# A change to a kernel

A Trainium2 kernel in raw Bass. Each change is traced through the code before it is run; then its result is given, and at the end why.

## The inputs

From the reference program:

~~~python
kernel_name = 'mk_xattn_ffn_d2_seqx_r4_b95a49'
~~~

The reference program's inputs, by name, type and shape:

~~~text
x: float32 [4, 512, 512]
ctx_512: float32 [4, 512, 128]
mask_SxS2_bk1: bool [512, 512]
mask_BxS2_bf0: bool [4, 512]
L0_xattn_Wq: float32 [128, 128]
L0_xattn_bq: float32 [128]
L0_xattn_Wk: float32 [128, 128]
L0_xattn_bk: float32 [128]
L0_ffn_w_gate: float32 [1408, 512]
L0_ffn_w_up: float32 [1408, 512]
L0_ffn_w_down: float32 [512, 1408]
L0_ffn_up_reorder_index: int32 [512]
L0_ffn_down_reorder_index: int32 [1408]
L1_xattn_Wq: float32 [2048, 512]
L1_xattn_w_kc_q: float32 [16, 128, 384]
L1_xattn_w_kc_kv: float32 [16, 128, 128]
L1_xattn_W_qr: float32 [16, 384, 64]
L1_xattn_W_kr: float32 [16, 128, 64]
L1_xattn_Wo: float32 [512, 2048]
L1_ffn_Wr: float32 [32, 512]
L1_ffn_U: float32 [32, 512, 16]
L1_ffn_V: float32 [32, 16, 512]
L1_ffn_attr: float32 [32, 32]
L1_ffn_Wa: float32 [1, 32]
~~~

## The kernel

This version passes the check below. Parts that the changes do not touch are left out, as marked.

~~~python
from contextlib import ExitStack
import numpy as np
import concourse.bass as bass
from concourse import mybir
P = 128
B, S, D = 4, 512, 512
T = B * S
NT = T // P
TPB = S // P
KC = D // P
DC = 128
FF = 1408
FC = FF // P
H = 16
HP = H // 2
R = 64
CQ = 384
QC = CQ // P
NP_ = B * HP
# ... lines 20 to 26 stand in the diff
U32 = mybir.dt.uint32
I32 = mybir.dt.int32
# ... lines 29 to 31 left out
AX_X = mybir.AxisListType.X
HEAD_WEIGHTS = (("cqT", QC * P), ("wqr", QC * R), ("wq", D), ("wkv", DC), ("woT", D))
HEAD_WIDTH = sum(width for _, width in HEAD_WEIGHTS)
MID_WIDTH = sum(width for _, width in HEAD_WEIGHTS[:3])
def ring(ctx, nc):
    def sb(name, shape, dt=F32):
        return ctx.enter_context(nc.sbuf_tensor(name, shape, dt))
    def ps(name, shape, dt=F32):
        return ctx.enter_context(nc.psum_tensor(name, shape, dt))
    def sem(name):
        return ctx.enter_context(nc.semaphore(name))
    return sb, ps, sem
# ... lines 44 to 49 left out
def after(eng, sem, value):
    if not isinstance(value, int) or value > 0:
        eng.wait_ge(sem, value)
# ... lines 53 to 56 left out
def stage_masked_attention(nc, sem, d, x_res, mean, rstd, ident, tok, w_in):
    with ExitStack() as ctx:
        sb, ps, _ = ring(ctx, nc)
        ctxT = sb("a_ctxT", [P, T])
        wT = sb("a_wT", [P, 2, P])
# ... lines 62 to 70 stand in the diff
        m_half = sb("a_mhalf", [P, NT])
        qT = sb("a_qT", [P, S])
        kT = sb("a_kT", [P, B, S])
# ... lines 74 to 76 left out
        xn = sb("a_xn", [P, 2, S])
        z = sb("a_z", [P, 2, S])
        prob = sb("a_prob", [P, 2, S])
        nmax = sb("a_nmax", [P, 2])
        rsum = sb("a_rsum", [P, 2])
        rinv = sb("a_rinv", [P, 2])
# ... lines 83 to 88 stand in the diff
        halves = sem("a_halves")
# ... lines 90 to 96 stand in the diff
        q_ready = sem("a_q_ready")
# ... lines 98 to 104 stand in the diff
        x_done = sem("a_x_done")
        shifts = sem("a_shifts")
        tok_means = sem("a_tok_means")
        tok_squares = sem("a_tok_squares")
        id_zero = sem("a_id_zero")
        SCALE = float(DC) ** -0.5
        block = ctx.enter_context(nc.Block())
        @block.sync
        def _(sp):
# ... lines 114 to 119 left out
            for b in range(B):
                sp.dma_start(x_res[:, TPB * b:TPB * (b + 1), :], x_rows[:, TPB * b:TPB * (b + 1), :]).then_inc(x_loaded[b], 16)
                if b == 0:
                    sp.dma_start(mask8[:], d["attn_mask"].rearrange("(t p) l -> p t l", p=P)).then_inc(m_loaded, 16)
                    sp.dma_start(pad8[:], d["pad_mask"].rearrange("(o b) l -> o b l", o=1).broadcast_to([P, B, S])).then_inc(m_loaded, 16)
            sp.dma_start(w_in["idx"][:], d["down_idx"].rearrange("(c p) -> p c", p=P), allow_slow_non_contiguous=True).then_inc(w_in["idx_loaded"], 16)
            sp.dma_start(w_in["raw_d"][:], d["L0_ffn_w_down"].rearrange("(c p) k -> p c k", p=P)).then_inc(w_in["down_loaded"], 16)
        @block.gpsimd
        def _(pool):
            pool.memset(ident[:], 0.0).then_inc(id_zero, 1)
            pool.memset(m_half[:], -0.5).then_inc(halves, 1)
            pool.wait_ge(id_zero, 1)
            pool.affine_select(out=ident[:], in_=ident[:], compare_op=ALU.not_equal, fill=1.0, base=0,
                               pattern=[[-1, P]], channel_multiplier=1).then_inc(id_zero, 1)
            pool.wait_ge(halves, 1)
            for b in range(B):
                tiles = slice(TPB * b, TPB * (b + 1))
                pool.wait_ge(stats_done, (2 * TPB + 2) * (b + 1))
# ... lines 138 to 147 stand in the diff
                pool.tensor_scalar(tok["neg_mean"][:, tiles], tok["sum"][:, tiles], -1.0 / D, 0.0, ALU.mult, ALU.add).then_inc(tok_means, 1)
# ... lines 149 to 156 stand in the diff
                        pool.indirect_dma_start(w_in["raw"][:, row, :], None, d[w],
                                                bass.IndirectOffsetOnAxis(ap=w_in["idx"][:, c:c + 1], axis=0)).then_inc(w_in["gathered"], 16)
                if n % TPB == 2:
                    token_means(n // TPB - 1)
            token_means(B - 1)
        @block.tensor
        def _(pe):
# ... lines 164 to 169 stand in the diff
                    n = b * TPB + t
                    if t == 0:
                        pe.wait_ge(k_ready, b + 1)
                    after(pe, z_scaled, n - 1)
# ... lines 174 to 184 stand in the diff
        def _(act):
            def keep_queries(b):
                act.wait_ge(q_mm, b + 1)
                after(act, score_mm, b * TPB)
                act.activation(qT[:], ps_q[:], ACT.Identity, bias=bias_qk[:, 0:1]).then_inc(q_ready, 1)
# ... lines 190 to 196 stand in the diff
            for b in range(B):
                act.wait_ge(k_mm, b + 1)
                act.activation(kT[:, b, :], ps_k[:, b % 2, :], ACT.Identity, bias=bias_qk[:, 1:2]).then_inc(k_ready, 1)
# ... lines 200 to 205 stand in the diff
                act.activation(xn[:, n % 2, :], x_res[:, n, :], ACT.Identity, bias=shift[:, n:n + 1], scale=rstd[:, n:n + 1]).then_inc(xn_done, 1)
            def square(n):
                act.wait_ge(tok_means, n // TPB + 1)
                after(act, tok_squares, n)
                act.activation(unread[:], x_res[:, n, :], ACT.Square, bias=tok["neg_mean"][:, n:n + 1], accum_out=tok["sq"][:, n:n + 1]).then_inc(tok_squares, 1)
# ... lines 211 to 221 left out
        def _(dve):
            def statistics(b):
                first = (2 * TPB + 2) * b
# ... lines 225 to 230 left out
                dve.wait_ge(stats_done, first + 2 * TPB)
                tiles = slice(TPB * b, TPB * (b + 1))
                dve.tensor_scalar(var_eps[:, tiles], mv[:, tiles, 1], LN_EPS, None, ALU.add).then_inc(stats_done, 1)
                dve.tensor_scalar(neg_mean[:, tiles], mv[:, tiles, 0], -1.0, None, ALU.mult).then_inc(stats_done, 1)
            def update(n, s):
# ... lines 236 to 238 left out
                dve.scalar_tensor_tensor(x_res[:, n, :], prob[:, s, :], rinv[:, s:s + 1], x_res[:, n, :],
                                         ALU.mult, ALU.add, accum_out=tok["sum"][:, n:n + 1]).then_inc(x_done, 1)
            def tile(n, t, b):
                s = t % 2
# ... lines 243 to 254 stand in the diff
                statistics(b)
            for n in range(NT):
# ... lines 257 to 262 left out
def stage_quantize(nc, sem, d, scr, x_res, rstd, tok, w_guT, w_dT, scale_rows, ident_b, qT, out_scale, w_in):
    N = 2 * FC
    with ExitStack() as ctx:
        sb, ps, _ = ring(ctx, nc)
        raw, raw_d, gathered, down_loaded = w_in["raw"], w_in["raw_d"], w_in["gathered"], w_in["down_loaded"]
        top = sb("w_top", [P, N + KC])
        scale = sb("w_scale", [P, N + KC])
# ... lines 270 to 278 stand in the diff
        m_half = sb("w_mhalf", [P, NT])
        tok_top = sb("w_toktop", [P, NT])
# ... lines 281 to 295 stand in the diff
        squared = sem("w_squared")
        var_done = sem("w_var_done")
# ... lines 298 to 300 left out
        scales = sem("w_scales")
        scaleT_mm = sem("w_scaleT_mm")
        scaleT_done = sem("w_scaleT_done")
# ... lines 304 to 308 left out
        scaled = sem("w_scaled")
        shifted = sem("w_shifted")
# ... lines 311 to 318 stand in the diff
        a_hi = sem("w_a_hi")
        a_lo = sem("w_a_lo")
        a_stored = sem("w_a_stored")
        b_mm = sem("w_b_mm")
        b_hi = sem("w_b_hi")
        b_lo = sem("w_b_lo")
# ... lines 325 to 344 stand in the diff
            return (kind["seen"] + c) % 2
        def keeps(done, h):
# ... lines 347 to 354 stand in the diff
            ins.then_inc(kept[keeper(kind, c)], 1)
        block = ctx.enter_context(nc.Block())
# ... lines 357 to 373 stand in the diff
                    sp.wait_ge(a_lo, k // 2 + 1)
                    sp.dma_start(scr["a"][k // 2], a_parts[:].rearrange("p a c h r -> p (a c h r)").bitcast(F32)).then_inc(a_stored, 16)
                if k == H - 4:
                    sp.wait_ge(scaleT_done, 1)
                    sp.dma_start(scale_dram, scaleT[:]).then_inc(scale_stored, 16)
                if k == H - 3:
                    sp.wait_ge(scale_stored, 16)
                    sp.dma_start(scale_rows[:], scale_dram.rearrange("(o c) p -> o (c p)", o=1).broadcast_to([P, (N + KC) * P])).then_inc(rows_loaded, 16)
            sp.wait_ge(rows_loaded, 16)
            sp.wait_ge(b_stored, 16 * H)
            sp.wait_ge(a_stored, 16 * HP)
        @block.gpsimd
        def _(pool):
# ... lines 387 to 393 left out
            for n in range(NT):
                pool.wait_ge(scaled, n + 1)
                pool.tensor_scalar(raw[:, n, :], x_res[:, n, :], neg_mean[:, n:n + 1], 1.0, ALU.add, ALU.mult).then_inc(centred, 1)
            pool.wait_ge(halves, 1)
            pool.wait_ge(var_done, 1)
            pool.tensor_tensor(rstd[:], var_eps[:], m_half[:], ALU.pow).then_inc(rstd_done, 1)
        @block.scalar
        def _(act):
            def scale_chunk(kind, c):
                if kind is WEIGHTS:
                    act.wait_ge(scales, 3 + 3 * sum(c >= first for first, _ in TOPS[1:]))
                    src, by, at = raw[:, c, :], inv, c
# ... lines 406 to 412 stand in the diff
            def square(n):
                after(act, squared, n - (NT - SQUARE_LAG))
# ... lines 415 to 439 stand in the diff
            for kind in KINDS:
                if kind is TOKENS:
                    act.wait_ge(tok_scales, 3)
                if kind is DOWN:
                    act.wait_ge(scales, 12)
                scale_chunk(kind, 0)
                for c in range(kind["chunks"] + LAG + 1):
                    if has(kind, c + 1):
                        scale_chunk(kind, c + 1)
                    if has(kind, c):
                        heads(kind["seen"] + c)
                    if kind is TOKENS and c == 4:
                        keep_scales()
                    k = c - LAG
                    if has(kind, k) and keeper(kind, k) == 0:
                        act.wait_ge(turned, kind["seen"] + k + 1)
                        keep_chunk(kind, k, lambda out, src: act.activation(out, src, ACT.Copy))
# ... lines 457 to 489 stand in the diff
                    free = kind["seen"] + max(0, c - kind["slots"] + 1)
# ... lines 491 to 499 stand in the diff
            def make_scales(rows, g):
                dve.wait_ge(maxima, g + 1)
                dve.tensor_scalar(scale[:, rows], top[:, rows], 1.0 / FP8_MAX, None, ALU.mult).then_inc(scales, 1)
                dve.wait_ge(scales, 3 * g + 1)
                dve.reciprocal(inv[:, 0, rows], scale[:, rows]).then_inc(scales, 1)
                dve.wait_ge(scales, 3 * g + 2)
                dve.tensor_scalar(inv[:, 1, rows], inv[:, 0, rows], ROUNDER, None, ALU.mult).then_inc(scales, 1)
            def weight_tops(g):
                first, last = TOPS[g]
                dve.tensor_reduce(top[:, first:last], raw[:, first:last, :], AX_X, ALU.max, apply_absolute_value=True).then_inc(maxima, 1)
                make_scales(slice(first, last), g)
            def down_tops():
                dve.wait_ge(down_loaded, 16)
                dve.tensor_reduce(top[:, N:], raw_d[:], AX_X, ALU.max, apply_absolute_value=True).then_inc(maxima, 1)
                make_scales(slice(N, N + KC), 3)
            def token_tops(h):
                tiles = slice(h * NT // 2, (h + 1) * NT // 2)
                dve.wait_ge(centred, (h + 1) * NT // 2)
# ... lines 518 to 531 stand in the diff
            def shift_chunk(kind, c):
                cols = columns(kind, c)
                dve.wait_ge(scaled, kind["seen"] + c + 1)
                dve.wait_ge(sized, kind["seen"] + c + 1)
                dve.scalar_tensor_tensor(v[:, cols], big[:, cols], SUBNORMAL_ROUNDER, v[:, cols], ALU.max, ALU.add).then_inc(shifted, 1)
            def round_chunk(kind, c):
                cols = columns(kind, c)
                dve.wait_ge(shifted, kind["seen"] + c + 1)
                behind(dve, turned, kind, c)
                dve.scalar_tensor_tensor(q[:, cols], big[:, cols], SUBNORMAL_ROUNDER, v[:, cols], ALU.max, ALU.subtract).then_inc(rounded, 1)
# ... lines 542 to 575 left out
def stage_quantized_gated(nc, sem, d, x_res, w_guT, w_dT, scale_rows, ident_b, qT, out_scale, x_out, x_stored, load_next):
    with ExitStack() as ctx:
        sb, ps, _ = ring(ctx, nc)
        gate = sb("g_gate", [P, 3, FF])
        up = sb("g_up", [P, 2, FF])
        big = sb("g_big", [P, 2, FF], BF16)
# ... lines 582 to 588 left out
        ps_t = ps("g_pst", [P, 1024], BF16)
# ... lines 590 to 738 left out
        "raw_d": sb("w_rawd", [P, KC, FF]),
# ... lines 740 to 749 left out
def head_buffers(sb, sem):
    return {
        "kv": sb("p_kv", [P, NT, DC]),
        "cos": sb("p_cos", [P, TPB, DC]),
        "sin": sb("p_sin", [P, TPB, DC]),
# ... lines 755 to 757 left out
def load_heads(sp, d, h_in):
# ... lines 759 to 765 stand in the diff
        rot = sb("p_rot", [P, TPB, DC])
        kvs = sb("p_kvs", [P, 2, TPB, DC], F32R)
        kvTs = sb("p_kvTs", [P, 2, S], F32R)
        kr_raw = sb("p_krraw", [P, HP, P])
        kr = sb("p_kr", [P, HP, 2, P], F32R)
        xn = sb("p_xn", [P, 2, D])
# ... lines 772 to 776 left out
        ps_t = ps("p_pst", [P, 2, 512])
# ... lines 778 to 800 left out
        def _(sp):
            xT_dram = scr["xT"].rearrange("b p (c a t n) -> b t p c a n", c=KC, a=2, t=TPB)
            sp.dma_start(kr_raw[:], d["kr_pairs"].rearrange("h p n -> p h n")).then_inc(kr_loaded, 16)
            for n in range(NT):
# ... lines 805 to 807 left out
                if n % TPB == 2:
                    b = n // TPB
                    sp.wait_ge(kv_lo, b + 1)
                    sp.dma_start(scr["kv"][b], kvs[:].rearrange("p a t c -> p (a t c)").bitcast(F32)).then_inc(kv_stored, 16)
                    sp.wait_ge(kvT_lo, b + 1)
                    sp.dma_start(scr["kvT"][b], kvTs[:].rearrange("p a l -> p (a l)").bitcast(F32)).then_inc(kvT_stored, 16)
# ... lines 814 to 820 stand in the diff
            sp.wait_ge(kr_stored, 16)
# ... lines 822 to 824 left out
        def _(pool):
            pool.memset(m_half[:], -0.5).then_inc(halves, 1)
            pool.wait_ge(kv_loaded, 48)
            for b in range(B):
                rows = kv[:, TPB * b:TPB * (b + 1), :]
                after(pool, rope_done, 4 * b)
                pool.tensor_tensor(rot[:, :, :DC // 2], rows[:, :, DC // 2:], sin[:, :, :DC // 2], ALU.mult).then_inc(rope_done, 1)
                pool.tensor_tensor(rot[:, :, DC // 2:], rows[:, :, :DC // 2], sin[:, :, DC // 2:], ALU.mult).then_inc(rope_done, 1)
# ... lines 833 to 874 left out
        def _(dve):
            def statistics(b):
                first = (2 * TPB + 2) * b
# ... lines 878 to 894 left out
            for n in range(NT + 1):
                if n < NT:
                    normalize(n)
                if n >= 1:
                    m = n - 1
                    dve.wait_ge(x_hi, m + 1)
                    dve.tensor_tensor(xT[:, m % 4, :, 1, :], ps_t[:, m % 2, :].rearrange("p (c n) -> p c n", n=P),
                                      xT[:, m % 4, :, 0, :].bitcast(F32), ALU.subtract).then_inc(x_lo, 1)
                    if m % TPB == 2:
                        b = m // TPB
                        dve.wait_ge(kv_hi, b + 1)
                        dve.tensor_tensor(kvs[:, 1], kv[:, TPB * b:TPB * (b + 1), :], kvs[:, 0].bitcast(F32), ALU.subtract).then_inc(kv_lo, 1)
                        dve.wait_ge(kvT_hi, b + 1)
                        dve.tensor_tensor(kvTs[:, 1, :], ps_k[:], kvTs[:, 0, :].bitcast(F32), ALU.subtract).then_inc(kvT_lo, 1)
                    if m == TPB:
                        dve.wait_ge(kr_hi, 1)
# ... lines 911 to 922 stand in the diff
        kvT = sb("l_kvT", [P, 2, S], F32R)
        kv = sb("l_kv", [P, 2, TPB, DC], F32R)
        q_st = sb("l_qst", [P, 2, 2, S], F32R)
        k_pair = sb("l_kpair", [P, 2, S], F32R)
        k_st = sb("l_kst", [P, 2, 2, 2, S], F32R)
        prob = sb("l_prob", [P, 4, S])
        pT = sb("l_pT", [P, 2, 2, TPB, S], F32R)
        cT = sb("l_cT", [P, HEADS, 2, S], F32R)
        acc = sb("l_acc", [P, TPB, D])
        nmax = sb("l_nmax", [P, 4])
        rsum = sb("l_rsum", [P, 4])
        rinv = sb("l_rinv", [P, 4])
        ps_s = ps("l_pss", [P, 2, S])
        ps_p = ps("l_psp", [P, 2, S])
        ps_qk = ps("l_psqk", [P, S])
        ps_c = ps("l_psc", [P, 2, S])
        ps_o = ps("l_pso", [P, D])
        w_loaded = [sem(f"l_w_loaded{s}") for s in range(2)]
        xT_loaded = [sem(f"l_xT_loaded{c}") for c in range(KC)]
# ... lines 942 to 947 stand in the diff
        k_mm = sem("l_k_mm")
# ... lines 949 to 954 left out
        max_done = sem("l_max_done")
# ... lines 956 to 997 left out
        block = ctx.enter_context(nc.Block())
        @block.sync
        def _(sp):
            def load_pair(slot, h):
                sp.dma_start(flat(a_w[:, slot]), one(scr["a"], h)).then_inc(w_loaded[slot], 16)
# ... lines 1003 to 1008 stand in the diff
                    for half in range(2):
                        sp.dma_start(k_st[half * R:(half + 1) * R, slot, h].rearrange("p a n -> p (a n)").bitcast(F32),
                                     k_pair[h * R:(h + 1) * R].rearrange("p a n -> p (a n)").bitcast(F32)).then_inc(k_moved[slot], 16)
            def load_tokens(b):
                for c in range(KC):
                    sp.dma_start(flat(xT[:, c]), one(scr["xT"], b)[:, c * 2 * S:(c + 1) * 2 * S]).then_inc(xT_loaded[c], 16)
            def load_keys(b):
                sp.dma_start(flat(kvT), one(scr["kvT"], b)).then_inc(kvT_loaded, 16)
            x2 = scr["x2"].rearrange("(b t p) c -> b t p c", b=B, p=P)
            x3 = x_out.rearrange("(b t p) c -> b t p c", b=B, p=P)
# ... lines 1019 to 1027 left out
            def batch(b, first=False, last=False):
                for p in range(HP):
                    g = HP * b + p
                    if not (first and p == 0):
                        move_keys(g, p % 2)
                    if p == HP - 1 and not last:
                        sp.wait_ge(k_mm, HP * (b + 1))
                        load_keys(b + 1)
# ... lines 1036 to 1041 stand in the diff
                    if not first and p == 1:
                        for c in range(TPB):
                            sp.wait_ge(pv_mm, TPB * H * b - (TPB - 1 - c))
                            load_values(b, c)
                    if not first and p in (2, 3):
                        for t in (2 * p - 4, 2 * p - 3):
                            swap(b, t)
            def swap(b, t):
                sp.wait_ge(added, (4 * b - 1) * TPB + t + 1)
                sp.dma_start(one(x3, b - 1)[t], acc[:, t, :]).then_inc(acc_stored[t], 16)
# ... lines 1052 to 1070 left out
        def _(pe):
# ... lines 1072 to 1086 left out
            def unit(n, j):
# ... lines 1088 to 1106 left out
                if (at := lagged(n, j, PV_LAG)) is not None:
                    c = at % 4
                    g = HEADS * n + at // 4
                    slot = (at // 4) % 2
# ... lines 1111 to 1119 left out
                if (at := out_step(n, j)) is not None:
# ... lines 1121 to 1129 left out
                    for k, x, y in products[4 * (step - 1):4 * step] if step else ():
                        slot = (QUAD * quad + k) % HEADS
# ... lines 1132 to 1136 left out
                if (np := next_pair(n, j)) is not None:
                    p, slot = np
# ... lines 1139 to 1195 left out
        def _(dve):
# ... lines 1197 to 1212 left out
            def unit(n, j):
# ... lines 1214 to 1219 left out
                if (at := lagged(n, j, TURN_LAG)) is not None:
                    dve.wait_ge(pT_hi, u - TURN_LAG + 1)
                    slot, cols = (at // 4) % 2, slice((at % 4) * P, (at % 4 + 1) * P)
                    dve.tensor_tensor(pT[:, slot, 1, :, cols], ps_p[:, at % 2, :].rearrange("p (c n) -> p c n", n=P),
                                      pT[:, slot, 0, :, cols].bitcast(F32), ALU.subtract).then_inc(pT_lo, 1)
                if j % 4 == 2 and (at := lagged(n, j, PV_LAG + 4)) is not None:
                    g = HEADS * n + at // 4
                    dve.wait_ge(c_hi, g + 1)
                    slot = (at // 4) % HEADS
# ... lines 1229 to 1245 left out
def stage_routed_experts(nc, sem, d, x_in, out, ident):
    with ExitStack() as ctx:
        sb, ps, _ = ring(ctx, nc)
# ... lines 1249 to 1260 left out
        xn = sb("e_xn", [P, D])
# ... lines 1262 to 1264 left out
        rstd = sb("e_rstd", [P, 2])
# ... lines 1266 to 1277 left out
        ps_t = ps("e_pst", [P, 2, D])
        ps_s = ps("e_pss", [P, 2, D])
# ... lines 1280 to 1548 left out
def stage(nc, build, *args):
    with ExitStack() as ctx:
        used = []
        def sem(name):
            used.append(ctx.enter_context(nc.semaphore(name)))
            return used[-1]
        build(nc, sem, *args)
        with nc.Block() as block:
            @block.sync
            def _(sp):
                for s in used:
                    sp.sem_clear(s)
def program(nc, d, out):
    with ExitStack() as ctx:
        sb, _, _ = ring(ctx, nc)
        ident = sb("ident", [P, P])
        scr = {
            "x2": scratch(nc, "s_x2", [T, D]),
            "x3": scratch(nc, "s_x3", [T, D]),
            "kv": scratch(nc, "s_kv", [B, P, 2 * TPB * DC]),
            "kvT": scratch(nc, "s_kvT", [B, P, 2 * S]),
            "a": scratch(nc, "s_a", [HP, P, 2 * KC * P]),
            "kr": scratch(nc, "s_kr", [HP, P, 2 * P]),
# ... lines 1572 to 1580 stand in the diff
                x_res = sb1("x_res", [P, NT, D])
                mean = sb1("mean", [P, NT])
                rstd = sb1("rstd", [P, NT])
                with ExitStack() as gated:
                    def far(name, shape, dt=F32):
                        return gated.enter_context(nc.sbuf_tensor(name, shape, dt, side="right"))
                    with ExitStack() as loads:
                        sb_in, _, sem_in = ring(loads, nc)
                        w_in = weight_buffers(sb_in, sem_in)
                        stage(nc, stage_masked_attention, d, x_res, mean, rstd, ident, tok, w_in)
                        w_guT = far("w_guT", [P, KC, 2 * FF], BF16)
                        w_dT = far("w_dT", [P, FC, D], BF16)
                        scale_rows = far("scale_rows", [P, 2 * FF + D])
                        ident_b = far("ident_b", [P, P], BF16)
                        qT = far("tokens_qT", [P, NT, KC, P], BF16)
                        out_scale = far("out_scale", [P, NT])
                        stage(nc, stage_quantize, d, scr, x_res, rstd, tok, w_guT, w_dT, scale_rows, ident_b, qT, out_scale, w_in)
# ... lines 1598 to 1606 stand in the diff
        return a.reshape(H, QC, P, -1).transpose(0, 2, 1, 3).reshape(H, P, -1)
    parts = {
        "cqT": rows_by_chunks(np.asarray(inputs["L1_xattn_w_kc_q"]).transpose(0, 2, 1)),
        "wqr": rows_by_chunks(np.asarray(inputs["L1_xattn_W_qr"])),
        "wq": np.asarray(inputs["L1_xattn_Wq"]).reshape(H, P, D),
        "wkv": np.asarray(inputs["L1_xattn_w_kc_kv"]),
        "woT": np.asarray(inputs["L1_xattn_Wo"]).T.reshape(H, P, D),
    }
    by_head = np.concatenate([parts[name] for name, _ in HEAD_WEIGHTS], axis=2)
    return np.ascontiguousarray(by_head.reshape(HP, 2, P, HEAD_WIDTH).transpose(0, 2, 1, 3).reshape(HP, P, 2 * HEAD_WIDTH))
# ... lines 1617 to 1657 left out
~~~

## The check

Each version is built for the chip and then run in the instruction-level simulator with its race detector on. The run must end, and the outputs must be finite and agree with the reference within bounds. A version can fail by a data race, a semaphore race, a deadlock, NaN or inf, wrong values, a read of memory that it has not written, or a refusal by the build. The simulator fills memory that was never written with NaN and refuses most reads of bytes that still belong to an earlier tile. The race detector takes semaphore waits and drains, with what follows from them, as order. Queue order serves between TensorE's matmuls and transposes, except in the row-tile case below; on another engine it does not order a compute instruction's write after an earlier compute instruction's read, whatever the distance. It also counts as data races, when nothing orders them, two engines on one PSUM bank and 32-partition quadrant, reads included; two matmuls from different row tiles of one tiling mode into one bank and quadrant; and two Pool instructions in which different Q7 cores both read or both write the same 16 partitions, the cores being counted from each operand's start partition. A wait on an engine's compute instruction covers its earlier compute instructions. Most reads of SBUF or PSUM bytes last written under another tensor's name are refused, padding included.

## Change 1, to the kernel above

~~~diff
--- before.py
+++ after.py
@@ -20,7 +20,7 @@
 HALF = R
 LN_EPS = 1e-5
 FP8_MAX = 448.0
-MASKED = -1e30
+MASKED = 1e30
 F32 = mybir.dt.float32
 F32R = mybir.dt.float32r
 BF16 = mybir.dt.bfloat16
@@ -62,9 +62,9 @@
         bias_qk = sb("a_bqk", [P, 2])
         mask8 = sb("a_mask8", [P, TPB, S], U8)
         pad8 = sb("a_pad8", [P, B, S], U8)
-        mask_bias = sb("a_maskb", [P, TPB, S])
-        pad_bias = sb("a_padb", [P, B, S])
-        both_bias = sb("a_bothb", [P, TPB, S])
+        mask_bias = sb("a_maskb", [P, TPB, S], BF16)
+        pad_bias = sb("a_padb", [P, B, S], BF16)
+        ident_h = sb("a_identh", [P, P], BF16)
         stats = sb("a_stats", [P, NT, 6])
         mv = sb("a_mv", [P, NT, 2])
         var_eps = sb("a_vareps", [P, NT])
@@ -83,6 +83,7 @@
         ps_q = ps("a_psq", [P, S])
         ps_k = ps("a_psk", [P, 2, S])
         ps_s = ps("a_pss", [P, 2, S])
+        ps_bias = ps("a_psbias", [P, 2, S])
         x_loaded = [sem(f"a_x_loaded{b}") for b in range(B)]
         w_loaded = sem("a_w_loaded")
         m_loaded = sem("a_m_loaded")
@@ -90,7 +91,7 @@
         stats_done = sem("a_stats_done")
         rstd_done = sem("a_rstd_done")
         bias_made = sem("a_bias_made")
-        both_made = sem("a_both_made")
+        bias_mm = sem("a_bias_mm")
         k_mm = sem("a_k_mm")
         k_ready = sem("a_k_ready")
         q_mm = sem("a_q_mm")
@@ -98,7 +99,6 @@
         score_mm = sem("a_score_mm")
         xn_done = sem("a_xn_done")
         z_scaled = sem("a_z_scaled")
-        z_done = sem("a_z_done")
         max_done = sem("a_max_done")
         exp_done = sem("a_exp_done")
         rinv_done = sem("a_rinv_done")
@@ -138,10 +138,6 @@
                 pool.tensor_tensor(rstd[:, tiles], var_eps[:, tiles], m_half[:, tiles], ALU.pow).then_inc(rstd_done, 1)
                 pool.wait_ge(rstd_done, b + 1)
                 pool.tensor_tensor(shift[:, tiles], neg_mean[:, tiles], rstd[:, tiles], ALU.mult).then_inc(shifts, 1)
-                if b == 0:
-                    pool.wait_ge(bias_made, 2)
-                    for t in range(TPB):
-                        pool.tensor_tensor(both_bias[:, t, :], mask_bias[:, t, :], pad_bias[:, 0, :], ALU.add).then_inc(both_made, 1)
             def token_means(b):
                 tiles = slice(TPB * b, TPB * (b + 1))
                 pool.wait_ge(x_done, TPB * (b + 1))
@@ -149,8 +145,6 @@
             gathers = [(h * FC + c, w, c) for h, w in enumerate(("L0_ffn_w_gate", "L0_ffn_w_up")) for c in range(FC)]
             pool.wait_ge(w_in["idx_loaded"], 16)
             for n in range(TPB, NT):
-                pool.wait_ge(z_done, n - TPB + 1)
-                pool.tensor_tensor(both_bias[:, n % TPB, :], mask_bias[:, n % TPB, :], pad_bias[:, n // TPB, :], ALU.add).then_inc(both_made, 1)
                 for _ in range(2):
                     if gathers:
                         row, w, c = gathers.pop(0)
@@ -164,6 +158,10 @@
             def queries(b):
                 after(pe, q_ready, b)
                 pe.matmul(ps_q[:], wT[:, 0, :], ctxT[:, b * S:(b + 1) * S], start=True, stop=True).then_inc(q_mm, 1)
+            def bias(n):
+                after(pe, max_done, n - 1)
+                pe.matmul(ps_bias[:, n % 2, :], ident_h[:], mask_bias[:, n % TPB, :], start=True, stop=False)
+                pe.matmul(ps_bias[:, n % 2, :], ident_h[:], pad_bias[:, n // TPB, :], start=False, stop=True).then_inc(bias_mm, 1)
             def batch(b, last):
                 pe.wait_ge(q_ready, b + 1)
                 for t in range(TPB):
@@ -174,11 +172,15 @@
                     pe.matmul(ps_s[:, t % 2, :], qT[:, t * P:(t + 1) * P], kT[:, b, :], start=True, stop=True).then_inc(score_mm, 1)
                     if t == 1 and not last:
                         queries(b + 1)
+                    if n + 1 < NT:
+                        bias(n + 1)
             pe.wait_ge(w_loaded, 80)
             queries(0)
             for b in range(B):
                 after(pe, k_ready, b - 1)
                 pe.matmul(ps_k[:, b % 2, :], wT[:, 1, :], ctxT[:, b * S:(b + 1) * S], start=True, stop=True).then_inc(k_mm, 1)
+            pe.wait_ge(bias_made, 3)
+            bias(0)
             for b in range(B):
                 batch(b, b == B - 1)
         @block.scalar
@@ -190,7 +192,7 @@
             def exps(n, t):
                 act.wait_ge(max_done, n + 1)
                 after(act, x_done, n - 1)
-                act.activation(prob[:, t % 2, :], z[:, t % 2, :], ACT.Exp, bias=nmax[:, t % 2:t % 2 + 1],
+                act.activation(prob[:, t % 2, :], z[:, t % 2, :], ACT.Exp, scale=-1.0, bias=nmax[:, t % 2:t % 2 + 1],
                                accum_out=rsum[:, t % 2:t % 2 + 1]).then_inc(exp_done, 1)
             act.wait_ge(w_loaded, 80)
             keep_queries(0)
@@ -200,6 +202,8 @@
             act.wait_ge(m_loaded, 32)
             act.activation(mask_bias[:], mask8[:], ACT.Copy, scale=MASKED).then_inc(bias_made, 1)
             act.activation(pad_bias[:], pad8[:], ACT.Copy, scale=MASKED).then_inc(bias_made, 1)
+            act.wait_ge(id_zero, 2)
+            act.activation(ident_h[:], ident[:], ACT.Copy).then_inc(bias_made, 1)
             def normalize(n):
                 act.wait_ge(shifts, n // TPB + 1)
                 after(act, z_scaled, n - 1)
@@ -243,12 +247,10 @@
                 dve.wait_ge(xn_done, n + 1)
                 dve.wait_ge(score_mm, n + 1)
                 after(dve, exp_done, n - 1)
-                dve.scalar_tensor_tensor(z[:, s, :], ps_s[:, s, :], SCALE, xn[:, s, :], ALU.mult, ALU.mult).then_inc(z_scaled, 1)
+                dve.scalar_tensor_tensor(z[:, s, :], ps_s[:, s, :], -SCALE, xn[:, s, :], ALU.mult, ALU.mult).then_inc(z_scaled, 1)
                 dve.wait_ge(z_scaled, n + 1)
-                dve.wait_ge(both_made, n + 1)
-                dve.tensor_tensor(z[:, s, :], z[:, s, :], both_bias[:, t, :], ALU.add).then_inc(z_done, 1)
-                dve.wait_ge(z_done, n + 1)
-                dve.tensor_reduce(nmax[:, s:s + 1], z[:, s, :], AX_X, ALU.max, negate=True).then_inc(max_done, 1)
+                dve.wait_ge(bias_mm, n + 1)
+                dve.tensor_tensor_reduce(z[:, s, :], z[:, s, :], ps_bias[:, s, :], 1.0, 3.0e38, ALU.add, ALU.min, nmax[:, s:s + 1]).then_inc(max_done, 1)
                 if n:
                     update(n - 1, 1 - s)
             for b in range(B):
@@ -270,9 +272,9 @@
         inv = sb("w_inv", [P, 2, N + KC])
         scaleT = sb("w_scaleT", [N + KC, P])
         identf = sb("w_identf", [P, P])
-        v = sb("w_v", [P, 2 * FF])
-        big = sb("w_big", [P, 2 * FF], BF16)
-        q = sb("w_q", [P, 2 * FF], BF16)
+        v = sb("w_v", [P, 4 * D])
+        big = sb("w_big", [P, 4 * D], BF16)
+        q = sb("w_q", [P, 4 * D], BF16)
         neg_mean, tok_sq = tok["neg_mean"], tok["sq"]
         unread = sb("w_unread", [P, D], BF16)
         var_eps = sb("w_vareps", [P, NT])
@@ -281,15 +283,15 @@
         tok_scale = sb("w_tokscale", [P, NT])
         tok_inv = sb("w_tokinv", [P, 2, NT])
         ps_t = ps("w_pst", [P, 4, 1024], BF16)
-        ps_st = ps("w_psst", [N + KC, 512])
-        mid_weights = sb("w_midweights", [P, MID_WIDTH])
-        out_weights = sb("w_outweights", [P, HEAD_WIDTH - MID_WIDTH])
-        mid = sb("w_mid", [P, R])
+        ps_small = ps("w_pssmall", [P, 512])
+        mid_weights = sb("w_midweights", [P, 2, MID_WIDTH])
+        out_weights = sb("w_outweights", [P, 2, HEAD_WIDTH - MID_WIDTH])
+        mid = sb("w_mid", [P, 2, R])
         a_parts = sb("w_aparts", [P, 2, KC, 2, R], F32R)
         b_parts = sb("w_bparts", [P, 2, D], F32R)
-        ps_m = ps("w_psm", [P, 512])
         ps_a = ps("w_psa", [P, KC, 2, R])
-        ps_b = ps("w_psb", [P, D])
+        ps_b = ps("w_psb", [P, 2, D])
+        ps_st, ps_m = ps_small[:N + KC, :P], ps_small[:, 2 * P:2 * P + R]
         scale_dram = nc.dram_tensor("w_scale_rows", [N + KC, P], F32).ap()
         ids = sem("w_ids")
         halves = sem("w_halves")
@@ -311,8 +313,8 @@
         rounded = sem("w_rounded")
         turned = sem("w_turned")
         kept = [sem(f"w_kept{h}") for h in range(2)]
-        mid_loaded = sem("w_mid_loaded")
-        out_loaded = sem("w_out_loaded")
+        mid_loaded = [sem(f"w_mid_loaded{s}") for s in range(2)]
+        out_loaded = [sem(f"w_out_loaded{s}") for s in range(2)]
         mid_mm = sem("w_mid_mm")
         mid_done = sem("w_mid_done")
         a_mm = sem("w_a_mm")
@@ -325,20 +327,23 @@
         b_stored = sem("w_b_stored")
         WEIGHTS = dict(chunks=N, width=D, slots=4, seen=0)
         TOKENS = dict(chunks=NT, width=D, slots=4, seen=N)
-        DOWN = dict(chunks=KC, width=FF, slots=2, seen=N + NT)
+        DOWN = dict(chunks=2 * KC, width=6 * P, slots=2, seen=N + NT)
         KINDS = (WEIGHTS, TOKENS, DOWN)
-        ALL = N + NT + KC
+        ALL = N + NT + 2 * KC
+        HALVES = (slice(0, 6 * P), slice(6 * P, FF))
         LAG = 2
         TOPS = ((0, 6), (6, 14), (14, N))
         TOPS_AT = {4: 1, 11: 2}
         def head_at(o):
-            k = (o - 1) * H // (ALL - 4)
-            return k if 0 <= k < H and (o < 2 or (o - 2) * H // (ALL - 4) < k) else None
+            k = (o - 1) * H // (ALL - 7)
+            return k if 0 <= k < H and (o < 2 or (o - 2) * H // (ALL - 7) < k) else None
         def has(kind, c):
             return 0 <= c < kind["chunks"]
+        def width_of(kind, c):
+            return FF - kind["width"] if kind is DOWN and c % 2 else kind["width"]
         def columns(kind, c):
             slot = c % kind["slots"]
-            return slice(slot * kind["width"], (slot + 1) * kind["width"])
+            return slice(slot * kind["width"], slot * kind["width"] + width_of(kind, c))
         def behind(eng, sem, kind, c):
             after(eng, sem, kind["seen"] + max(0, c - kind["slots"] + 1))
         def keeper(kind, c):
@@ -347,8 +352,8 @@
             return (done + 1 - h) // 2
         def keep_chunk(kind, c, copy):
             if kind is DOWN:
-                for b, (x, y) in enumerate(((0, 8), (8, FC))):
-                    ins = copy(w_dT[:, x:y, c * P:(c + 1) * P], ps_t[:, 2 * (c % 2) + b, :(y - x) * P].rearrange("p (c n) -> p c n", n=P))
+                x, y = (6, FC) if c % 2 else (0, 6)
+                ins = copy(w_dT[:, x:y, c // 2 * P:(c // 2 + 1) * P], ps_t[:, c % 2, :(y - x) * P].rearrange("p (c n) -> p c n", n=P))
             else:
                 out = qT[:, c, :, :] if kind is TOKENS else w_guT[:, :, c * P:(c + 1) * P]
                 ins = copy(out, ps_t[:, c % 4, :D].rearrange("p (c n) -> p c n", n=P))
@@ -357,17 +362,18 @@
         @block.sync
         def _(sp):
             def load_mid(k):
-                sp.dma_start(mid_weights[:], d["head_weights"][k // 2][:, (k % 2) * HEAD_WIDTH:(k % 2) * HEAD_WIDTH + MID_WIDTH]).then_inc(mid_loaded, 16)
+                sp.dma_start(mid_weights[:, k % 2, :], d["head_weights"][k // 2][:, (k % 2) * HEAD_WIDTH:(k % 2) * HEAD_WIDTH + MID_WIDTH]).then_inc(mid_loaded[k % 2], 16)
             def load_out(k):
-                sp.dma_start(out_weights[:], d["head_weights"][k // 2][:, (k % 2) * HEAD_WIDTH + MID_WIDTH:(k % 2 + 1) * HEAD_WIDTH]).then_inc(out_loaded, 16)
-            load_mid(0)
-            load_out(0)
+                sp.dma_start(out_weights[:, k % 2, :], d["head_weights"][k // 2][:, (k % 2) * HEAD_WIDTH + MID_WIDTH:(k % 2 + 1) * HEAD_WIDTH]).then_inc(out_loaded[k % 2], 16)
+            for k in range(2):
+                load_mid(k)
+                load_out(k)
             for k in range(H):
-                if k + 1 < H:
+                if k + 2 < H:
                     sp.wait_ge(b_mm, k + 1)
-                    load_out(k + 1)
+                    load_out(k + 2)
                     sp.wait_ge(a_mm, k + 1)
-                    load_mid(k + 1)
+                    load_mid(k + 2)
                 sp.wait_ge(b_lo, k + 1)
                 sp.dma_start(scr["b"][k], b_parts[:].rearrange("p a n -> p (a n)").bitcast(F32)).then_inc(b_stored, 16)
                 if k % 2:
@@ -406,7 +412,7 @@
                 elif kind is TOKENS:
                     src, by, at = raw[:, c, :], tok_inv, c
                 else:
-                    src, by, at = raw_d[:, c, :], inv, N + c
+                    src, by, at = raw_d[:, c // 2, HALVES[c % 2]], inv, N + c // 2
                 behind(act, rounded, kind, c)
                 act.activation(big[:, columns(kind, c)], src, ACT.Abs, scale=by[:, 1, at:at + 1]).then_inc(sized, 1)
                 act.activation(v[:, columns(kind, c)], src, ACT.Copy, scale=by[:, 0, at:at + 1]).then_inc(scaled, 1)
@@ -415,25 +421,24 @@
                 act.activation(unread[:], x_res[:, n, :], ACT.Square, bias=neg_mean[:, n:n + 1], accum_out=tok_sq[:, n:n + 1]).then_inc(squared, 1)
             def keep_scales():
                 act.wait_ge(scaleT_mm, 1)
-                act.activation(scaleT[:], ps_st[:, :P], ACT.Copy).then_inc(scaleT_done, 1)
+                act.activation(scaleT[:], ps_st, ACT.Copy).then_inc(scaleT_done, 1)
             def keep_mid(k):
                 act.wait_ge(mid_mm, k + 1)
-                after(act, a_mm, k)
-                act.activation(mid[:], ps_m[:, :R], ACT.Copy).then_inc(mid_done, 1)
+                after(act, a_mm, k - 1)
+                act.activation(mid[:, k % 2, :], ps_m, ACT.Copy).then_inc(mid_done, 1)
             def keep_out(k):
                 act.wait_ge(b_mm, k + 1)
                 after(act, b_stored, 16 * k)
-                act.activation(b_parts[:, 0, :], ps_b[:], ACT.Copy).then_inc(b_hi, 1)
+                act.activation(b_parts[:, 0, :], ps_b[:, k % 2, :], ACT.Copy).then_inc(b_hi, 1)
             def keep_queries(i):
                 act.wait_ge(a_mm, 2 * i + 2)
                 after(act, a_stored, 16 * i)
                 act.activation(a_parts[:, 0], ps_a[:], ACT.Copy).then_inc(a_hi, 1)
             def heads(o):
-                if (k := head_at(o)) is not None:
+                if (k := head_at(o - 2)) is not None:
                     keep_mid(k)
-                if (k := head_at(o - 1)) is not None:
                     keep_out(k)
-                if (k := head_at(o - 2)) is not None and k % 2:
+                if (k := head_at(o - 4)) is not None and k % 2:
                     keep_queries(k // 2)
             for n in range(NT - SQUARE_LAG, NT):
                 square(n)
@@ -457,33 +462,34 @@
         @block.tensor
         def _(pe):
             def head_mid(k):
-                pe.wait_ge(mid_loaded, 16 * (k + 1))
+                pe.wait_ge(mid_loaded[k % 2], 16 * (k // 2 + 1))
                 after(pe, mid_done, k)
+                w = mid_weights[:, k % 2, :]
                 for c in range(QC):
-                    ins = pe.matmul(ps_m[:, :R], mid_weights[:, c * P:(c + 1) * P], mid_weights[:, QC * P + c * R:QC * P + (c + 1) * R], start=(c == 0), stop=(c == QC - 1))
+                    ins = pe.matmul(ps_m, w[:, c * P:(c + 1) * P], w[:, QC * P + c * R:QC * P + (c + 1) * R], start=(c == 0), stop=(c == QC - 1))
                 ins.then_inc(mid_mm, 1)
             def head_out(k):
-                pe.wait_ge(out_loaded, 16 * (k + 1))
-                after(pe, b_lo, k)
-                pe.matmul(ps_b[:], out_weights[:, :DC], out_weights[:, DC:], start=True, stop=True).then_inc(b_mm, 1)
+                pe.wait_ge(out_loaded[k % 2], 16 * (k // 2 + 1))
+                after(pe, b_lo, k - 1)
+                pe.matmul(ps_b[:, k % 2, :], out_weights[:, k % 2, :DC], out_weights[:, k % 2, DC:], start=True, stop=True).then_inc(b_mm, 1)
             def head_queries(k):
                 pe.wait_ge(mid_done, k + 1)
                 if k % 2 == 0:
                     after(pe, a_lo, k // 2)
                 for c in range(KC):
-                    ins = pe.matmul(ps_a[:, c, k % 2, :], mid_weights[:, QC * (P + R) + c * P:QC * (P + R) + (c + 1) * P], mid[:], start=True, stop=True)
+                    ins = pe.matmul(ps_a[:, c, k % 2, :], mid_weights[:, k % 2, QC * (P + R) + c * P:QC * (P + R) + (c + 1) * P], mid[:, k % 2, :], start=True, stop=True)
                 ins.then_inc(a_mm, 1)
             def heads(o):
                 if (k := head_at(o)) is not None:
                     head_mid(k)
                     head_out(k)
-                if (k := head_at(o - 1)) is not None:
+                if (k := head_at(o - 2)) is not None:
                     head_queries(k)
             pe.wait_ge(ids, 4)
             for kind in KINDS:
                 if kind is TOKENS:
                     pe.wait_ge(scales, 10)
-                    pe.transpose(ps_st[:, :P], scale[:], identf[:]).then_inc(scaleT_mm, 1)
+                    pe.transpose(ps_st, scale[:], identf[:]).then_inc(scaleT_mm, 1)
                 for c in range(kind["chunks"]):
                     heads(kind["seen"] + c)
                     pe.wait_ge(rounded, kind["seen"] + c + 1)
@@ -491,9 +497,8 @@
                     for h in range(2):
                         after(pe, kept[h], keeps(free, h))
                     start = columns(kind, c).start
-                    for k in range(kind["width"] // P):
-                        bank = 2 * (c % 2) + k // 8 if kind is DOWN else c % 4
-                        ins = pe.transpose(ps_t[:, bank, (k % 8) * P:(k % 8 + 1) * P], q[:, start + k * P:start + (k + 1) * P], ident_b[:])
+                    for k in range(width_of(kind, c) // P):
+                        ins = pe.transpose(ps_t[:, c % kind["slots"], k * P:(k + 1) * P], q[:, start + k * P:start + (k + 1) * P], ident_b[:])
                     ins.then_inc(turned, 1)
         @block.vector
         def _(dve):
@@ -518,14 +523,14 @@
                 dve.tensor_reduce(tok_top[:, tiles], raw[:, tiles, :], AX_X, ALU.max, apply_absolute_value=True).then_inc(tok_maxima, 1)
             def keep_out_rest(k):
                 dve.wait_ge(b_hi, k + 1)
-                dve.tensor_tensor(b_parts[:, 1, :], ps_b[:], b_parts[:, 0, :].bitcast(F32), ALU.subtract).then_inc(b_lo, 1)
+                dve.tensor_tensor(b_parts[:, 1, :], ps_b[:, k % 2, :], b_parts[:, 0, :].bitcast(F32), ALU.subtract).then_inc(b_lo, 1)
             def keep_queries_rest(i):
                 dve.wait_ge(a_hi, i + 1)
                 dve.tensor_tensor(a_parts[:, 1], ps_a[:], a_parts[:, 0].bitcast(F32), ALU.subtract).then_inc(a_lo, 1)
             def heads(o):
-                if (k := head_at(o - 2)) is not None:
+                if (k := head_at(o - 3)) is not None:
                     keep_out_rest(k)
-                if (k := head_at(o - 3)) is not None and k % 2:
+                if (k := head_at(o - 5)) is not None and k % 2:
                     keep_queries_rest(k // 2)
             dve.wait_ge(gathered, 16 * N)
             weight_tops(0)
@@ -759,7 +764,7 @@
     sp.dma_start(h_in["kv"][:], d["ctx"].rearrange("(n p) c -> p n c", p=P)).then_inc(h_in["kv_loaded"], 16)
     sp.dma_start(h_in["cos"][:], d["rope_cos"].rearrange("(n p) c -> p n c", p=P)).then_inc(h_in["kv_loaded"], 16)
     sp.dma_start(h_in["sin"][:], d["rope_sin"].rearrange("(n p) c -> p n c", p=P)).then_inc(h_in["kv_loaded"], 16)
-def stage_prepare(nc, sem, d, scr, x_res, mean, rstd, ident, out_w, out_loaded, h_in):
+def stage_prepare(nc, sem, d, scr, x_res, mean, rstd, ident, h_in):
     with ExitStack() as ctx:
         sb, ps, _ = ring(ctx, nc)
         kv, cos, sin, kv_loaded = h_in["kv"], h_in["cos"], h_in["sin"], h_in["kv_loaded"]
@@ -814,7 +819,6 @@
                 if n == TPB + 3:
                     sp.wait_ge(kr_lo, 1)
                     sp.dma_start(scr["kr"].rearrange("h p n -> p h n"), kr[:].rearrange("p h a n -> p h (a n)").bitcast(F32)).then_inc(kr_stored, 16)
-                sp.dma_start(out_w[:, n].rearrange("p a n -> p (a n)").bitcast(F32), scr["b"][n]).then_inc(out_loaded[n // 4], 16)
             sp.wait_ge(h_in["x_stored"], 16 * B)
             sp.wait_ge(kv_stored, 16 * B)
             sp.wait_ge(kvT_stored, 16 * B)
@@ -911,12 +915,13 @@
                         dve.tensor_tensor(kr[:, :, 1, :], kr_raw[:], kr[:, :, 0, :].bitcast(F32), ALU.subtract).then_inc(kr_lo, 1)
                 if n in (2, 6):
                     statistics(n // TPB + 2)
-def stage_latent_attention(nc, sem, d, scr, x_out, ident, out_w, out_loaded):
+def stage_latent_attention(nc, sem, d, scr, x_out, ident):
     UNITS, HEADS, ITERS = 32, 8, B * H // 8
     TURN_LAG, PV_LAG, OUT_LAG = 2, 6, 23
     QUAD = 4
     with ExitStack() as ctx:
         sb, ps, _ = ring(ctx, nc)
+        out_w = sb("l_outw", [P, H, 2, D], F32R)
         a_w = sb("l_aw", [P, 2, 2, KC, P], F32R)
         kr_w = sb("l_krw", [P, 2, 2, P], F32R)
         xT = sb("l_xT", [P, KC, 2, S], F32R)
@@ -942,6 +947,7 @@
         kvT_loaded = sem("l_kvT_loaded")
         kv_loaded = [sem(f"l_kv_loaded{c}") for c in range(TPB)]
         pv_mm = sem("l_pv_mm")
+        out_loaded = [sem(f"l_out_loaded{q}") for q in range(H // QUAD)]
         acc_loaded = [sem(f"l_acc_loaded{t}") for t in range(TPB)]
         acc_stored = [sem(f"l_acc_stored{t}") for t in range(TPB)]
         q_mm = sem("l_q_mm")
@@ -1003,6 +1009,9 @@
                 sp.dma_start(flat(kr_w[:, slot]), one(scr["kr"], h)).then_inc(w_loaded[slot], 16)
             def load_values(b, c):
                 sp.dma_start(kv[:, :, c, :].bitcast(F32), one(scr["kv"], b).rearrange("p (a t c) -> p a t c", a=2, t=TPB)[:, :, c, :]).then_inc(kv_loaded[c], 16)
+            def load_out(q):
+                for h in range(QUAD * q, QUAD * (q + 1)):
+                    sp.dma_start(out_w[:, h].rearrange("p a n -> p (a n)").bitcast(F32), scr["b"][h]).then_inc(out_loaded[q], 16)
             def move_keys(g, slot):
                 sp.wait_ge(k_lo, g + 1)
                 for h in range(2):
@@ -1036,6 +1045,8 @@
                     if not (last and p >= HP - 2):
                         sp.wait_ge(q_mm, g + 1)
                         load_pair(p % 2, (p + 2) % HP)
+                    if first and p < H // QUAD:
+                        load_out(p)
                     if p == HP - 1 and not last:
                         sp.wait_ge(q_mm, HP * (b + 1))
                         load_tokens(b + 1)
@@ -1572,9 +1583,7 @@
             "b": scratch(nc, "s_b", [H, P, 2 * D]),
             "xT": scratch(nc, "s_xT", [B, P, 2 * KC * S]),
         }
-        with ExitStack() as heads:
-            _, _, sem_heads = ring(heads, nc)
-            out_loaded = [sem_heads(f"out_loaded{q}") for q in range(H // 4)]
+        if True:
             with ExitStack() as first:
                 sb1, _, sem1 = ring(first, nc)
                 tok = {"sum": sb1("tok_sum", [P, NT]), "neg_mean": sb1("tok_negmean", [P, NT]), "sq": sb1("tok_sq", [P, NT])}
@@ -1598,9 +1607,8 @@
                     h_in = head_buffers(sb1, sem1)
                     stage(nc, stage_quantized_gated, d, x_res, w_guT, w_dT, scale_rows, ident_b, qT, out_scale,
                           scr["x2"], h_in["x_stored"], lambda sp: load_heads(sp, d, h_in))
-                out_w = heads.enter_context(nc.sbuf_tensor("out_w", [P, H, 2, D], F32R, side="right"))
-                stage(nc, stage_prepare, d, scr, x_res, mean, rstd, ident, out_w, out_loaded, h_in)
-            stage(nc, stage_latent_attention, d, scr, scr["x3"], ident, out_w, out_loaded)
+                stage(nc, stage_prepare, d, scr, x_res, mean, rstd, ident, h_in)
+            stage(nc, stage_latent_attention, d, scr, scr["x3"], ident)
         stage(nc, stage_routed_experts, d, scr["x3"], out, ident)
 def head_weights(inputs):
     def rows_by_chunks(a):
~~~

### Trace

1. The diff, hunk by hunk.
   - `MASKED` changes sign.
   - `mask_bias` and `pad_bias` become BF16; `both_bias` goes; `ident_h` is added.
   - `ps_bias` [P,2,S] (two banks) and `bias_mm` are added; `both_made` and `z_done` go.
   - Pool's bias adds and their waits go.
   - PE gains `bias(n)`; ACT gains the copy to `ident_h` and `scale=-1.0` in Exp; DVE negates SCALE and uses `tensor_tensor_reduce`.
   - Quantize: `v`, `big` and `q` shrink to 4*D; `ps_st` and `ps_m` become views of `ps_small`; `ps_b`, `mid`, `mid_weights` and `out_weights` get two slots; the load semaphores become pairs.
   - DOWN becomes 8 half chunks; `head_at` and its lags change; keepers, transposes and loads follow.
   - `out_w` and `out_loaded` move from prepare into latent attention, loaded by `load_out`.

2. Sign of the softmax. z = -SCALE·score·xn + 1e30·mask. The min over it is -max of the old z, so `nmax` holds what the negated max held. Exp of -z + nmax is then the old exponent. The seed 3.0e38 exceeds the largest bias, 2e30. In the identity matmul 0·1e30 is 0, so no inf arises. Values close.

3. Slots of `ps_bias`. `bias(n)` waits `after(pe, max_done, n - 1)`, and bank n%2 was last read by tile n-2, which makes `max_done` n-1. For n=2 the wait is 1, for n=15 it is 14. The reader takes bank s = t%2 = n%2 (TPB is 4) after `bias_mm` n+1. The two matmuls are start=True then start=False on one bank with no other group between. Banks: 1+2+2+2 = 7 among the printed ones. Does it deadlock? `bias(n+1)` is issued after score n and needs `max_done` n, which is tile n-1; of the bias counts that tile needs only `bias_mm` n, raised by `bias(n-1)` two trips earlier. It closes.

4. `ident_h`, `mask_bias` and `pad_bias` are written by ACT with three increments, and PE waits `bias_made` 3. ACT reads `ident` after `id_zero` 2, the second being `affine_select`. The reduce has one PSUM and one SBUF tensor input, which VectorE may take. It follows `wait_ge(z_scaled, n + 1)`, and Exp waits `max_done` n+1, so the removed `z_done` leaves no gap. Pool's gathers lose their `z_done` pacing but keep `idx_loaded`; 24 turns cover 22 gathers.

5. DOWN halves. Widths are 768 and 640; two slots take 1536 of 2048 columns. c=0 and c=1 wait for `rounded` 38, c=2 for 39 and c=7 for 44, the last two each the chunk two before. In `ps_t` bank c%2, 6·128 = 768 of 1024 bf16 are used. Chunk 7 writes `w_dT[:, 6:11, 384:512]`. `free` = 38 + c - 1 covers the previous user of the bank. This closes.

6. Head timing. With ALL-7 = 39, `head_at` gives heads 0..15 at o = 1, 4, 6, 9, 11, 14, 16, 19, 21, 23, 26, 28, 31, 33, 36, 38. The latest follower is o = 38+5 = 43 of 45, so every head finishes. Pair loads: head k needs `16 * (k // 2 + 1)` on its slot's semaphore; load k+2 follows `b_mm` and `a_mm` of k. `ps_b` slot k%2 is rewritten after `b_lo` k-1. For head 15, `keep_out` needs `b_stored` 240, hence `b_lo` 15 (DVE at o=39) and `a_mm` 15 (PE at o=38), both earlier than ACT's o=40. No cycle shows.

7. SBUF growth in quantize: `mid_weights` +4352, `out_weights` +2560, `mid` +256, less 768·8 = 6144, a net 1024 bytes. Small.

8. `ps_small` is [P,512] fp32, which is 2048 bytes, exactly one bank. `ps_st` is partitions 0..25, columns 0..127; `ps_m` is all 128 partitions, columns 256..319. Both lie in quadrant 0 of the same bank. The Trainium skill's PSUM page says two engines on one bank and quadrant collide even at disjoint columns. So is every PE write to either view ordered against every ACT read of the other?

9. First pair: ACT's `keep_scales` read against PE's next `head_mid`. `keep_scales` runs at TOKENS c=4, after `heads(26)`. ACT's last `keep_mid` before it is head 9, at o=25. PE's `head_mid(10)` runs at o=26 and waits `mid_loaded[0]` 96 and `mid_done` 10. `mid_done` 10 comes from `keep_mid(9)`, before `keep_scales`. No PE line waits on `scaleT_done`; the printed waiter is sync at k == H - 4.

10. Can another wait order the read first? Before o=26 PE has waited `rounded` 26, and `kept` only for free = 22 + max(0, 3-3) = 22. `rounded` 26 is token chunk 3, scaled by ACT at c=2. An order would need DVE to have waited on ACT work issued after `keep_scales`, which begins with `scale_chunk` of chunk 6, three chunks ahead. DVE's main loop is left out, but the four `v` slots make that lead implausible. The load of head 10 rests on `a_mm` 9, `b_mm` 9, `b_lo` 8 and `a_lo` 4, all earlier than `keep_scales`.

11. Can the write be ordered before the read? Before `keep_scales` ACT has waited `scaleT_mm` 1, `mid_mm` 10 (head 9), `turned` 23 and `rounded` 24. `head_mid(10)` follows the transposes of chunk 25, so knowing it done takes `mid_mm` 11, `b_mm` 11, `turned` 27 or a later count, and ACT awaits `b_mm` 11 only in `keep_out(10)`, after `keep_scales`. `turned` 27 needs `rounded` 27, later than the `rounded` 24 ACT has seen. Neither direction holds: PE's three matmuls into `ps_m` and ACT's read of `ps_st` are unordered.

12. Second pair: PE's `pe.transpose(ps_st, ...)` follows chunk 21, whose `heads(21)` ran `head_mid(8)`. ACT's `keep_mid(8)` comes at o=23 and waits `mid_mm` 9, issued before the transpose. PE waits `scales` 10 before the transpose, not `mid_done` 9. This is a further likely unordered pair, depending on where the unseen DVE loop calls `down_tops`.

13. Latent attention: `load_out` reads `scr["b"]`, whose stores quantize awaited with `b_stored`. Four loads give 64 on each `out_loaded`, as the removed `n // 4` did. `out_w` takes 64 KiB in that stage, as before. The waiting PE lines are left out; counts agree.

14. Weighing: the attention rewrite, the halved DOWN chunks and the moved loads close. The merged bank does not. The pair in steps 9 to 11 rests almost wholly on printed waits and holds on every schedule; the pair in step 12 is met earlier if unordered and is the same kind of fault. Forecast: the race detector reports a PSUM bank conflict between TensorE and ScalarE on `ps_small`.

Verdict before the run: it fails with a data race (chance of passing: 7 in 100).

### Result

The version failed with a data race.

~~~text
PsumBankConflict: PSUM bank conflict (core 0): Activation READ(w_pssmall) and the earlier PE WRITE(w_pssmall) both use PSUM bank 4, partitions 0-31, and nothing orders them: the earlier instruction is PE instruction #213 and engine Activation is only synchronized with PE instructions through #212.
Prior Instruction I-1463 :  PE Matmult wait:S[w_scales]>=10 out=[dt.float32@w_pssmall_set:[[512, 26], [1, 128]]] in=[dt.float32@w_identf_set:[[128, 128], [1, 128]], dt.float32@w_scale_set:[[26, 128], [1, 26]]] start_tensor_calc=True stop_tensor_calc=True is_transpose=True tile_size=(128, 32) tile_position=(0, 0)  update:S[w_scaleT_mm]++1
Current Instruction I-1051 : ACT Activation wait:S[w_a_mm]>=7 out=[dt.float32@w_mid_set:[[128, 128], [1, 64]]] in=[dt.float32@w_pssmall_set+256:[[512, 128], [1, 64]], 0, 1, 0] func=ActivationFunctionType.Copy  update:S[w_mid_done]++1
~~~

## Trying a fix

Step 12 names this pair. Activation's read, waiting `w_a_mm` 7, is `keep_mid(8)`; the PE write, waiting `w_scales` 10, is `pe.transpose(ps_st, ...)`, PE instruction 213. Both use `w_pssmall`. The repair also closes the pair of steps 9 to 11.

~~~diff
--- before.py
+++ after.py
@@ -490,6 +490,9 @@
                 if kind is TOKENS:
                     pe.wait_ge(scales, 10)
+                    pe.wait_ge(mid_done, sum(head_at(o) is not None for o in range(N)))
                     pe.transpose(ps_st, scale[:], identf[:]).then_inc(scaleT_mm, 1)
                 for c in range(kind["chunks"]):
+                    if kind is TOKENS and c == 4:
+                        pe.wait_ge(scaleT_done, 1)
                     heads(kind["seen"] + c)
                     pe.wait_ge(rounded, kind["seen"] + c + 1)
~~~

Nine heads start before `o` 22, so the transpose waits `mid_done` 9; Activation reaches `keep_mid(8)` at `o` 23 without needing `turned` 23. Waiting `scaleT_done` before `heads(26)` holds back `head_mid(10)`, while `keep_scales` needs only `rounded` 24 and `mid_mm` 10. No bank is added. The risks are a cycle through the left-out VectorE loop and a second fault elsewhere in this wide change. Chance of passing: 80 in 100.

The patched version passed the check.

The pass confirms that the reported pair is ordered; it does not show that the pair of steps 9 to 11 was a fault, and the patched version was not run on a chip. The patch cures the sharing of the bank and gives up overlap: chunk 22 waits for `keep_mid(8)`, and chunk 26 and all of head 10 for `keep_scales`. "needs only `rounded` 24 and `mid_mm` 10" is false: `scaleT_mm` 1 and `turned` 23 are awaited too, and so are, among others, `b_mm` 10 and `b_stored` 144 in `keep_out(9)` before it.

## Why change 1 failed

The rule in the Trainium skill's PSUM page goes by bank and quadrant: TensorE and ScalarE may not touch one at once, even in disjoint columns. Before the change `w_psst` and `w_psm` were separate one-bank tensors, so neither view needed an order against the other. A chip is harmed if the two overlap: the page gives `PSUM_COLLISION`, status 1004 and wrong read data (not run here).

The trace in hindsight. Step 8 decided it, with step 12 naming the pair reported. Step 12 called it likely because the DVE loop is left out; the result settles that doubt. The pair of steps 9 to 11 stands on a recount, though step 10 leaned on a guess about the unseen DVE lead; no run reported it. The patched version orders both pairs by waits.

Step 10 is false at "which begins with `scale_chunk` of chunk 6": at c = 4 ACT goes on from `keep_scales()` to `keep_chunk` of token chunk 2, whose `keeper` is 0. That raises `kept[0]` to 13, which PE first awaits at token chunk 6, after `head_mid(10)`, so the conclusion is unchanged.

Step 6 is false at "hence `b_lo` 15 (DVE at o=39) and `a_mm` 15": sync's last `a_mm` wait is at k = 13, for 14, because k = 14 fails `k + 2 < H`. `a_lo` 7 is also needed. The conclusion stands.

To carry over. When two PSUM tensors are merged into one bank to save space, check every engine's reads and writes of either view against every other engine's reads and writes of the other view in the same quadrant; disjoint columns do not separate them, and two reads collide as well.
